# Group-normalised masked attention in two directions with output projection and residual

A Trainium2 kernel in raw Bass, and a series of changes to it. Each change is traced through the code, then its result is given.

`project` normalises the input by groups, splits inputs and weights into rounded F32R high and low parts, and writes the q, k and v projections to HBM. `attend` walks 32 heads as 16 pairs on one schedule that every compute engine follows: a prologue and then numbered slots with the steps `max`, `diagonal`, `shift`, `scores` and `values`. For each of 40 score tiles per head the tensor engine fills a PSUM bank, the vector engine adds the causal mask if the tile has a masked square, the scalar engine takes two exponentials, and the Pool or vector engine makes the low part for the value matmuls. Counting semaphores order the engines, and `count` and `taken` turn a tile number into the increment to wait for. Each head ends with an output projection in `rows_bank` and the residual add.

## The inputs

The reference program's inputs, by name, type and shape:

~~~text
x: float32 [2, 16, 128, 1024]
L0_conv_Wq_lb: float32 [8, 64, 1024]
L0_conv_Wk_lb: float32 [8, 64, 1024]
L0_conv_Wv_lb: float32 [8, 64, 1024]
L0_conv_Wq_la: float32 [8, 64, 1024]
L0_conv_Wk_la: float32 [8, 64, 1024]
L0_conv_Wv_la: float32 [8, 64, 1024]
L0_conv_Wo: float32 [1024, 1024]
~~~

## The kernel

This version passes the check below. Parts that the changes do not touch are left out, as marked.

~~~python
from contextlib import ExitStack
import concourse.bass as bass
from concourse import mybir
F32 = mybir.dt.float32
F32R = mybir.dt.float32r
BF16 = mybir.dt.bfloat16
ALU = mybir.AluOpType
ACT = mybir.ActivationFunctionType
AX = mybir.AxisListType
P = 128
B = 2
T = 2048
D = 1024
E = 64
HEADS = 8
KINDS = 2
LB, LA = 0, 1
G_HEADS = KINDS * B * HEADS
NC = D // P
NQ = 512
GROUP = 32
GN_EPS = 1e-5
SCALE = float(E) ** -0.5
MASKED = -1.0e30
def reached(eng, sem, value):
    if isinstance(value, int) and value <= 0:
        return
    eng.wait_ge(sem, value)
BLOCKS = 16
PAIR_BLOCKS = 8
V_RAWS = 4
TOK = T // P
V_TILES = PAIR_BLOCKS * (T // NQ)
TILES_KIND = V_TILES + TOK
HALF = T // 2
X_UNITS = 2 * NC
X_SLOTS = 4
X_PLACES = 12
FIRST_ORDER = (0, 1, 4, 5, 2, 3, 6, 7)
def project(nc, xT, wqk, wv, qk_h, qk_l, v_h, v_l):
    with ExitStack() as ctx:
        def sb(name, shape, dt=F32):
            return ctx.enter_context(nc.sbuf_tensor(name, shape, dt))
        def sem(name):
            return ctx.enter_context(nc.semaphore(name))
# ... lines 46 to 64 left out
        with nc.sbuf_tensor("x_first", [P, X_PLACES - X_SLOTS, HALF], F32) as x_first:
# ... lines 66 to 68 left out
        bank = [ctx.enter_context(nc.psum_tensor(f"proj{n}", [P, NQ], F32)) for n in range(8)]
# ... lines 70 to 96 left out
        def blocks(eng, final, body):
            turns = PAIR_BLOCKS // 2 - final
            with eng.Fori(1, turns) as m:
                for u in range(2):
                    body(2 * m + u, u, True)
            if final:
                for u in range(2):
                    body(2 * turns + u, u, False)
        def tile(b, kind, t):
            return (b * KINDS + kind) * TILES_KIND + t
        def raw(b, kind, n):
            return 2 + (b * KINDS + kind) * PAIR_BLOCKS + n
        def unit(b, h):
            return (h // 2, h % 2) if b == 0 else (h % NC, h // NC)
        def columns(half):
            return slice(half * HALF, (half + 1) * HALF)
        def place(b, h):
            return h % X_PLACES if b == 0 else h % X_SLOTS
        def staged(n):
            return xs[:, n, :] if n < X_SLOTS else x_first[:, n - X_SLOTS, :]
        def loads(b, again, h):
            if b == 0:
                return h // X_PLACES + 1
            return 2 + (again * X_UNITS + h) // X_SLOTS + 1
        def wait_x_low(eng, b, h):
            if b == 0:
                eng.wait_ge(x_low_pool, h + 1)
            elif h % 2 == 0:
                eng.wait_ge(x_low_pool, X_UNITS + h // 2 + 1)
            else:
                eng.wait_ge(x_low_dve, h // 2 + 1)
        block = ctx.enter_context(nc.Block())
        @block.sync
        def _(sp):
            def load_w(src, r):
                reached(sp, w_low, r)
                sp.dma_start(w_raw[:, :], src).then_inc(w_loaded, 16)
            def load_x(b, again, h):
                if b == 0 and h >= X_PLACES:
                    wait_x_low(sp, 0, h - X_PLACES)
                elif b == 1 and h < X_SLOTS:
                    sp.wait_ge(v_low, again * V_RAWS + h + 1)
                elif b == 1 and again:
                    wait_x_low(sp, 1, h - X_SLOTS)
                elif b == 1:
                    sp.wait_ge(x_counted, X_UNITS + h - X_SLOTS + 1)
                c, half = unit(b, h)
                sp.dma_start(staged(place(b, h)), xT[b, c][:, columns(half)]).then_inc(x_loaded[place(b, h)], 16)
            def load_v(b, kind):
                for k in range(V_RAWS):
                    if (b, kind) == (0, LA):
                        sp.wait_ge(x_counted, 2 * X_UNITS - X_SLOTS + k + 1)
                    elif kind == LA:
                        sp.wait_ge(v_low, 2 * V_RAWS + k + 1)
                    else:
                        wait_x_low(sp, b, X_UNITS - X_SLOTS + k)
                    sp.dma_start(xs[:, k, :], wv[kind, k]).then_inc(v_loaded[k], 16)
            def store(high, low, t, n):
                slot = t % 2
                for dst, stage, done, stored in ((high, stage_h, out_high, stored_h), (low, stage_l, out_low, stored_l)):
                    sp.wait_ge(done, n + 1)
                    sp.dma_start(dst, stage[:, slot, :].bitcast(F32)).then_inc(stored[slot], 16)
            def load_later(b, kind, n):
                later = (n + (kind * PAIR_BLOCKS + 2)) % BLOCKS
                load_w(wqk[bass.ds(later, 1)].rearrange("a p d -> (a p) d"), n + raw(b, kind, 0))
            def store_qk(b, kind, n, q, position):
                row = n // 4 * (B * 4) + n % 4 + (kind * 2 * B + b) * 4
                store(*(kept[bass.ds(row, 1), :, q * NQ:(q + 1) * NQ].rearrange("a p t -> (a p) t")
                        for kept in (qk_h, qk_l)), q, position)
# ... lines 166 to 171 left out
                    def one(n, u, more, b=b, kind=kind):
                        if more:
                            load_later(b, kind, n)
                        for q in range(T // NQ):
                            store_qk(b, kind, n, q, n * 4 + tile(b, kind, q))
# ... lines 177 to 205 left out
            for s in (*stored_h, *stored_l):
                sp.wait_ge(s, 16 * (B * KINDS * TILES_KIND // 2))
        def low_x(eng, b, h, done):
            c, half = unit(b, h)
            eng.wait_ge(x_high, b * X_UNITS + h + 1)
            eng.tensor_tensor(xl[:, c, columns(half)], staged(place(b, h)), xh[:, c, columns(half)].bitcast(F32),
                              ALU.subtract).then_inc(done, 1)
        @block.gpsimd
        def _(pool):
            for h in range(X_UNITS):
                low_x(pool, 0, h, x_low_pool)
            for h in range(0, X_UNITS, 2):
                low_x(pool, 1, h, x_low_pool)
        @block.tensor
        def _(pe):
            products = ((wh, xh), (wh, xl), (wl, xh))
            def product(t, c, of):
                u, q = t // 4, t % 4
                for w, x in of:
                    last = nc.tensor.matmul(bank[t][:, :], w[:, u, c, :], x[:, c, q * NQ:(q + 1) * NQ],
                                            start=(c == 0 and w is wh and x is xh), stop=(c == NC - 1 and w is wl))
                return last
            def sum_mean(k, chunks):
                pe.wait_ge(channel_ready, k + 1)
                reached(pe, var_ready, k)
                nc.tensor.matmul(bank[7][:, chunks], average[:, :], channel[:, chunks, 0],
                                 start=True, stop=True).then_inc(mean_summed, 1)
            def sum_var(k, chunks):
                pe.wait_ge(spread_ready, k + 1)
                nc.tensor.matmul(bank[7][:, NC + chunks.start:NC + chunks.stop], average[:, :], spread[:, chunks],
                                 start=True, stop=True).then_inc(var_summed, 1)
# ... lines 237 to 256 left out
            def first_blocks_again():
                pe.wait_ge(w_low, raw(1, LB, 0))
                for at, t in enumerate(FIRST_ORDER):
                    pe.wait_ge(out_low, tile(1, LB, 0) - 8 + t + 1)
                    for c in range(NC):
                        if at % 4 == 0:
                            wait_x_low(pe, 1, at // 4 * NC + c)
                        last = product(t, c, products)
                    last.then_inc(tile_done, 1)
            pe.wait_ge(average_ready, 5)
            for b in range(B):
                for kind in range(KINDS):
# ... lines 269 to 288 left out
                    for t in range(TOK):
# ... lines 290 to 304 left out
                        last.then_inc(tile_done, 1)
        def split_block(eng, high, u, r, freed):
            reached(eng, tile_done, freed)
            if high:
                eng.wait_ge(w_loaded, r * 16 + 16)
                eng.activation(wh[:, u, :, :], w_raw[:, :].rearrange("p (c e) -> p c e", c=NC),
                               ACT.Copy).then_inc(w_high, 1)
            else:
                eng.wait_ge(w_high, r + 1)
                eng.tensor_tensor(wl[:, u, :, :], w_raw[:, :].rearrange("p (c e) -> p c e", c=NC),
                                  wh[:, u, :, :].bitcast(F32), ALU.subtract).then_inc(w_low, 1)
        def split_v(eng, high, b, kind):
            reached(eng, tile_done, tile(b, kind, 0))
            for k in range(V_RAWS):
# ... lines 319 to 326 left out
                else:
                    eng.wait_ge(v_high, r * V_RAWS + k + 1)
                    eng.tensor_tensor(vl[:, cs, :], src, vh[:, cs, :].bitcast(F32),
                                      ALU.subtract).then_inc(v_low, 1)
        def high_out(eng, t, n):
            slot = t % 2
            eng.wait_ge(tile_done, n + 1)
            reached(eng, stored_h[slot], n // 2 * 16)
            reached(eng, out_low, n - 1)
            eng.activation(stage_h[:, slot, :], bank[t % 8][:, :], ACT.Copy).then_inc(out_high, 1)
        def low_out(eng, t, n):
            slot = t % 2
            eng.wait_ge(out_high, n + 1)
            reached(eng, stored_l[slot], n // 2 * 16)
            eng.tensor_tensor(stage_l[:, slot, :], bank[t % 8][:, :], stage_h[:, slot, :].bitcast(F32),
                              ALU.subtract).then_inc(out_low, 1)
        def weights_and_tiles(eng, high, b, between):
            part_out = high_out if high else low_out
            for kind in range(KINDS):
                def one(n, u, more, b=b, kind=kind):
                    for q in range(T // NQ):
                        part_out(eng, 4 * u + q, n * 4 + tile(b, kind, q))
                    if more:
                        split_block(eng, high, u, n + raw(b, kind, 0), n * 4 + tile(b, kind, 4))
# ... lines 351 to 366 left out
        AGAIN = {8: (0, 1), 9: (2, 3), 11: (4, 5), 12: (6, 7)}
        @block.scalar
        def _(act):
            def high_x(b, h):
                c, half = unit(b, h)
                if b == 0 and half == 0:
                    act.wait_ge(x_normal, c + 1)
                elif b == 0:
                    act.wait_ge(x_normal_act, c + 1)
                else:
                    act.wait_ge(x_normal, NC + h + 1)
                    act.wait_ge(tile_done, tile(0, LA, V_TILES + (half + 1) * TOK // 2))
                nc.scalar.activation(xh[:, c, columns(half)], staged(place(b, h)), ACT.Copy).then_inc(x_high, 1)
            def root(k, chunks):
                act.wait_ge(var_ready, k + 1)
                nc.scalar.activation(deviation[:, chunks], group_var[:, chunks],
                                     ACT.Sqrt).then_inc(deviation_ready, 1)
            def between_first(kind, at, t):
                if kind == LA and at == "before" and t == 5:
                    root(NC, slice(0, NC))
                if kind == LA and at == "before" and t in AGAIN:
                    for h in AGAIN[t]:
                        high_x(1, h)
            def between_second(kind, at, t):
                if at == "first" and t < 2:
                    for h in range(X_UNITS - 8 + 4 * t, X_UNITS - 4 + 4 * t):
                        high_x(1, h)
            for u in range(2):
                split_block(act, True, u, u, 0)
            for c in range(NC):
                root(c, slice(c, c + 1))
                act.wait_ge(offset_ready, c + 1)
                n = place(0, 2 * c + 1)
                nc.scalar.activation(staged(n), staged(n), ACT.Identity, bias=offset[:, c:c + 1],
# ... lines 401 to 406 left out
        def _(dve):
            def count_x(b, h):
                c, half = unit(b, h)
                n = place(b, h)
                dve.wait_ge(x_loaded[n], 16 * loads(b, False, h))
                for q in range(2):
                    last = nc.vector.bn_stats(stats[:, c, 2 * half + q, :], staged(n)[:, q * NQ:(q + 1) * NQ])
                last.then_inc(x_counted, 1)
            def gather(k, chunks, counted):
                dve.wait_ge(x_counted, counted)
                for c in range(chunks.start, chunks.stop):
                    last = nc.vector.bn_aggr(channel[:, c, :], stats[:, c, :, :])
                last.then_inc(channel_ready, 1)
            def centred(k, chunks):
                dve.wait_ge(mean_summed, k + 1)
                nc.vector.tensor_copy(group_mean[:, chunks], bank[7][:, chunks]).then_inc(dve_step, 1)
                dve.wait_ge(dve_step, 4 * k + 1)
                nc.vector.tensor_tensor(centre[:, chunks], channel[:, chunks, 0], group_mean[:, chunks],
                                        ALU.subtract).then_inc(dve_step, 1)
                dve.wait_ge(dve_step, 4 * k + 2)
                nc.vector.tensor_tensor(square[:, chunks], centre[:, chunks], centre[:, chunks],
                                        ALU.mult).then_inc(dve_step, 1)
                dve.wait_ge(dve_step, 4 * k + 3)
                nc.vector.tensor_tensor(spread[:, chunks], square[:, chunks], channel[:, chunks, 1],
                                        ALU.add).then_inc(spread_ready, 1)
            def variance(k, chunks):
                dve.wait_ge(var_summed, k + 1)
                nc.vector.tensor_scalar(group_var[:, chunks], bank[7][:, NC + chunks.start:NC + chunks.stop], GN_EPS,
                                        None, ALU.add).then_inc(var_ready, 1)
            def inverted(k, chunks):
                dve.wait_ge(deviation_ready, k + 1)
                nc.vector.reciprocal(inverse[:, chunks], deviation[:, chunks]).then_inc(dve_step, 1)
                dve.wait_ge(dve_step, 4 * k + 4)
            def normal_x(b, h):
                c, _ = unit(b, h)
                n = place(b, h)
                dve.wait_ge(x_loaded[n], 16 * loads(b, True, h))
                nc.vector.tensor_scalar(staged(n), staged(n), group_mean[:, c:c + 1], inverse[:, c:c + 1],
                                        ALU.subtract, ALU.mult).then_inc(x_normal, 1)
            def between_first(kind, at, t):
                if kind == LB and at == "before":
# ... lines 448 to 465 left out
            def between_second(kind, at, t):
                if at == "first" and t < 2:
                    for h in range(X_UNITS - 8 + 4 * t, X_UNITS - 4 + 4 * t):
                        if t:
                            normal_x(1, h)
                        if h % 2:
                            low_x(dve, 1, h, x_low_dve)
            nc.vector.memset(average[:, :], 0.0).then_inc(average_ready, 1)
            dve.wait_ge(average_ready, 1)
            for k in range(P // GROUP):
                part = slice(k * GROUP, (k + 1) * GROUP)
                nc.vector.memset(average[part, part], 1.0 / GROUP).then_inc(average_ready, 1)
            for h in range(2):
                count_x(0, h)
# ... lines 480 to 482 left out
            for c in range(NC):
# ... lines 484 to 490 left out
                inverted(c, chunk)
                nc.vector.tensor_scalar(offset[:, chunk], group_mean[:, chunk], inverse[:, chunk], -1.0,
                                        ALU.mult, ALU.mult).then_inc(offset_ready, 1)
                normal_x(0, 2 * c)
                if c + 1 < NC:
                    gather(c + 1, slice(c + 1, c + 2), 2 * c + 4)
            weights_and_tiles(dve, False, 0, between_first)
            weights_and_tiles(dve, False, 1, between_second)
STAGES = T // NQ
S_TILES = 40
M_UNITS = 40
AHEAD = 4
P_PLACES = 5
SCORE_BANKS = 3
TURN_BANKS = 2
M_AHEAD = 23
PAIRS = G_HEADS // 2
RR = T // 16
JP = 8
OP_PIECES = 24
DIAGONAL_SLOT = {2: 4, 3: 17, 0: 22, 1: 30}
SHIFT_SLOT = {2: 7, 3: 19, 0: 24, 1: 32}
LEAVE_SLOT = {3: 0, 0: 7, 1: 12, 2: 24}
DIVIDE_SLOT = {3: 1, 0: 9, 1: 14, 2: 26}
ROUND_SLOT = {("high", 0): 4, ("high", 1): 5, ("low", 0): 6, ("low", 1): 7}
OP_SLOT = {n: (9, 23)[n // 12] + n % 12 for n in range(OP_PIECES)}
ADD_SLOT = {0: 21, 1: 35}
LOAD_TILE = (2, 5, 8, 11, 15)
LOW_DVE = (3,)
LOW_POOL = (0, 1, 2)
WO_UNITS = 16
WO_SLOT = {w: 12 + 3 * w // 2 for w in range(WO_UNITS)}
HIGH_DVE = ()
def score_tile(kind, t):
    s = 0
    while t >= 4 * (s + 1):
        t -= 4 * (s + 1)
        s += 1
    over = t - 4 * s
    qb, j = (s, t) if kind == LB else (STAGES - 1 - s, TOK - 1 - t)
    if over < 0:
        return s, t, qb, j, 0, NQ, None
    if kind == LB:
        return s, t, qb, j, over * P, NQ - over * P, over * P
    return s, t, qb, j, 0, NQ - over * P, NQ - (over + 1) * P
# ... lines 536 to 579 left out
def prologue():
    return ([("max", False, n) for n in range(4)] + [("diagonal", False, 0), ("shift", False, 0)]
            + [("max", False, n) for n in range(4, 12)] + [("diagonal", False, 1),
               ("shift", False, 1)]
            + [("max", False, n) for n in range(12, M_AHEAD)]
            + [("scores", False, t) for t in range(AHEAD)])
def attend(nc, x_res, wo, qk_h, qk_l, v_h, v_l, out):
    with ExitStack() as ctx:
        def sb(name, shape, dt=F32):
            return ctx.enter_context(nc.sbuf_tensor(name, shape, dt))
        def sem(name):
            return ctx.enter_context(nc.semaphore(name))
        q1 = sb("q1", [P, 2, T], F32R)
        q2 = sb("q2", [P, 2, T], F32R)
        k1 = sb("k1", [P, 2, T], F32R)
        k2 = sb("k2", [P, 2, T], F32R)
        VC = 3 * E + 1
        v = sb("v", [P, 2, TOK, VC], F32R)
        probs = sb("probs", [P, P_PLACES, NQ])
        p_high = sb("p_high", [P, P_PLACES, NQ], F32R)
        p_low = sb("p_low", [P, P_PLACES, NQ], F32R)
        acc_s = sb("acc_s", [P, NQ])
        inv_c = sb("inv_c", [E, NQ // 32])
        inv = sb("inv", [E, NQ])
        o_full = sb("o_full", [P, JP, RR])
        o_high = sb("o_high", [P, JP, RR], F32R)
        o_low = sb("o_low", [P, JP, RR], F32R)
        wo_h = sb("wo_h", [P, JP, D], F32R)
        wo_l = sb("wo_l", [P, JP, D], F32R)
        res = sb("res", [P, 2, NQ])
        part_max = sb("part_max", [P, 2, 4, 4])
        minus_max = sb("minus_max", [P, 2, 4], F32R)
        eye = sb("eye", [P, P], F32R)
        diagonal = sb("diagonal", [P, 4, P], F32R)
        below = sb("below", [P, P], F32R)
        beyond = sb("beyond", [P, P], F32R)
        def bank(name):
            return ctx.enter_context(nc.psum_tensor(name, [P, NQ], F32))
        scores = [bank(f"scores{n}") for n in range(SCORE_BANKS)]
        turning = [bank(f"turning{n}") for n in range(TURN_BANKS)]
        acc = [bank(f"acc{n}") for n in range(2)]
        rows_bank = bank("rows")
        first_loaded = [sem(f"first_loaded{p}") for p in range(2)]
        second_loaded = [sem(f"second_loaded{p}") for p in range(2)]
        v_loaded = [sem(f"v_loaded{p}") for p in range(2)]
        wo_loaded = [sem(f"wo_loaded{n}") for n in range(2)]
        wo_high = sem("wo_high")
        wo_split = sem("wo_split")
        res_loaded = [sem(f"res_loaded{n}") for n in range(2)]
        cleared = sem("cleared")
        eye_made = sem("eye_made")
        consts = sem("consts")
        max_scored = sem("max_scored")
        max_masked = sem("max_masked")
        max_read = sem("max_read")
        max_ready = sem("max_ready")
        diagonal_made = sem("diagonal_made")
        row_ready = sem("row_ready")
        shift_ready = sem("shift_ready")
        scored = sem("scored")
        score_masked = sem("score_masked")
        exp_done = sem("exp_done")
        high_act = sem("high_act")
        high_dve = sem("high_dve")
        low_pool = sem("low_pool")
        low_dve = sem("low_dve")
        weighed = sem("weighed")
        acc_copied = sem("acc_copied")
        divide_step = sem("divide_step")
        o_ready = sem("o_ready")
# ... lines 650 to 654 left out
        def pairs(eng, body):
            for i in range(PAIRS):
                after = i + 1 - (i + 1 == PAIRS)
                body(i, LB if i < PAIRS // 2 else LA,
                     None if i + 1 == PAIRS else LB if after < PAIRS // 2 else LA)
        def heads(eng, do):
            for step, _, n in prologue():
                do(step, LB, 0, 0, n)
            def pair(i, kind, then):
                for p in range(2):
                    of = kind if p == 0 else then
                    following = (i, 1) if p == 0 else (i + 1, 0)
                    has_before = p == 1 or not isinstance(i, int) or i > 0
                    for step, later, n in slots(of is not None, has_before):
                        if later:
                            do(step, of, *following, n)
                        else:
                            do(step, kind, i, p, n)
            pairs(eng, pair)
            for step in ("leave", "invert", "spread", "divide"):
                do(step, LA, PAIRS, 0, 3)
            for part, half in ROUND_SLOT:
                do("round " + part, None, PAIRS, 0, half)
            for half in range(2):
                for n in range(12 * half, 12 * half + 12):
                    do("project", None, PAIRS, 0, n)
                do("add", None, PAIRS, 0, half)
        places = {}
        def take_place(step, kind, i, p, n):
            if step in ("max", "shift"):
                places[step, 2 * i + p, n] = len(places)
        heads(None, take_place)
        taken_by = list(places)
        def turn_bank(step, i, p, n):
            return turning[places[step, 2 * i + p, n] % TURN_BANKS]
        def wait_turn(eng, step, i, p, n):
            place = places[step, 2 * i + p, n]
            if place >= TURN_BANKS:
                before, head, unit = taken_by[place - TURN_BANKS]
                if before == "max":
                    eng.wait_ge(max_read, head * M_UNITS + unit + 1)
                else:
                    eng.wait_ge(shift_ready, head * STAGES + unit + 1)
        def count(i, p, per_head, n):
            return i * (2 * per_head) + (p * per_head + n)
        def score_bank(i, p, n):
            return scores[count(i, p, S_TILES, n) % SCORE_BANKS]
        def taken(members, n):
            return n // 4 * len(members) + sum(m <= n % 4 for m in members)
        HIGH_ACT = tuple(m for m in range(4) if m not in HIGH_DVE)
        def wait_one(eng, sem, members, i, p, n):
            reached(eng, sem, count(i, p, S_TILES // 4 * len(members), taken(members, n)))
        def wait_high(eng, i, p, n):
            if n % 4 in HIGH_DVE:
                wait_one(eng, high_dve, HIGH_DVE, i, p, n)
            else:
                wait_one(eng, high_act, HIGH_ACT, i, p, n)
        def wait_low(eng, i, p, n):
            if n % 4 in LOW_DVE:
                wait_one(eng, low_dve, LOW_DVE, i, p, n)
            else:
                wait_one(eng, low_pool, LOW_POOL, i, p, n)
        def low_part(eng, done, kind, i, p, n):
            part = slice(0, score_tile(kind, n % S_TILES)[5])
            wait_high(eng, i, p, n)
            reached(eng, weighed, count(i, p, S_TILES, n - P_PLACES + 1))
            eng.tensor_tensor(p_low[:, n % P_PLACES, part], probs[:, n % P_PLACES, part],
                              p_high[:, n % P_PLACES, part].bitcast(F32), ALU.subtract).then_inc(done, 1)
        def first_head(i, p):
            return isinstance(i, int) and (i, p) == (0, 0)
        def put_diagonal(eng, i, p, n):
            eng.wait_ge(max_ready, count(i, p, STAGES, n + 1))
            reached(eng, row_ready, count(i, p, STAGES, n))
            eng.tensor_tensor(diagonal[:, :, :],
                              eye[:, :].bitcast(F32).rearrange("p (a q) -> p a q", a=1).broadcast_to([P, 4, P]),
                              minus_max[:, n % 2, :].rearrange("p (r a) -> p r a", a=1)
                              .bitcast(F32).broadcast_to([P, 4, P]), ALU.mult).then_inc(diagonal_made, 1)
        block = ctx.enter_context(nc.Block())
        @block.sync
        def _(sp):
            def load_head(i, p, kind, during=None):
                row = i + kind * PAIRS // 2
                def at(tile):
                    if during is not None:
                        sp.wait_ge(weighed, count(*during, S_TILES, tile))
                for dst, loaded, kept, key, tile in (
                        (q1[0:E], first_loaded, qk_h, False, LOAD_TILE[0]), (k1[0:E], first_loaded, qk_h, True, None),
# ... lines 742 to 751 left out
            def residual(g, half):
                reached(sp, stored[half], g * 16)
                sp.dma_start(res[:, half, :], x_res[bass.ds(g, 1)].rearrange("a p d -> (a p) d")
                             [:, half * NQ:(half + 1) * NQ]).then_inc(res_loaded[half], 16)
            def rows_out(g, half):
                sp.wait_ge(added, g * 2 + (half + 1))
                sp.dma_start(out[bass.ds(g, 1)].rearrange("a p d -> (a p) d")[:, half * NQ:(half + 1) * NQ],
                             res[:, half, :]).then_inc(stored[half], 16)
# ... lines 760 to 785 left out
        def _(pool):
            nc.gpsimd.memset(probs[:, 0, 0 * P:1 * P], 0.0).then_inc(eye_made, 1)
            nc.gpsimd.memset(probs[:, 0, 1 * P:2 * P], 0.0).then_inc(eye_made, 1)
            nc.gpsimd.memset(probs[:, 0, 2 * P:3 * P], 0.0).then_inc(eye_made, 1)
            pool.wait_ge(eye_made, 3)
            nc.gpsimd.affine_select(out=probs[:, 0, 0 * P:1 * P], in_=probs[:, 0, 0 * P:1 * P], compare_op=ALU.not_equal, fill=1.0,
# ... lines 792 to 807 left out
            def do(step, kind, i, p, n):
                if step == "scores" and n % 4 in LOW_POOL:
                    low_part(pool, low_pool, kind, i, p, n)
            heads(pool, do)
        @block.scalar
        def _(act):
            def do(step, kind, i, p, n):
                if step == "shift":
                    act.wait_ge(row_ready, count(i, p, STAGES, n + 1))
                    qb = n if kind == LB else STAGES - 1 - n
                    nc.scalar.activation(q2[E:E + 1, p, qb * NQ:(qb + 1) * NQ],
                                         turn_bank("shift", i, p, n)[E:E + 1, :],
                                         ACT.Copy).then_inc(shift_ready, 1)
                elif step == "scores":
                    s, at, _, _, _, cols, square = score_tile(kind, n)
                    if square is None:
                        act.wait_ge(scored, count(i, p, S_TILES, n + 1))
                    else:
                        act.wait_ge(score_masked, count(i, p, 4 * STAGES, at + 1))
                    wait_low(act, i, p, n - P_PLACES)
                    nc.scalar.activation(probs[:, n % P_PLACES, 0:cols], score_bank(i, p, n)[:, 0:cols], ACT.Exp,
                                         scale=SCALE).then_inc(exp_done, 1)
                    if n % 4 in HIGH_ACT:
                        reached(act, weighed, count(i, p, S_TILES, n - P_PLACES + 1))
                        nc.scalar.activation(p_high[:, n % P_PLACES, 0:cols], score_bank(i, p, n)[:, 0:cols], ACT.Exp,
                                             scale=SCALE).then_inc(high_act, 1)
                elif step == "leave":
                    tiles = -1 if n == 3 else 2 * (n + 1) * (n + 2) - 1
                    act.wait_ge(weighed, count(i, p, S_TILES, tiles + 1))
                    reached(act, o_ready, count(i, p, STAGES, -1 if n == 3 else n))
                    nc.scalar.activation(acc_s[:, :].rearrange("p (a j r) -> p a j r", a=2, j=JP),
                                         acc[n % 2][:, :].rearrange("p (r j a) -> p a j r", j=JP, a=2),
                                         ACT.Copy).then_inc(acc_copied, 1)
                elif step == "weights":
                    act.wait_ge(wo_loaded[n % 2], 16 * (n // 2 + 1))
                    nc.scalar.activation(wo_h[:, n // 2, (n % 2) * NQ:(n % 2 + 1) * NQ], res[:, n % 2, :],
                                         ACT.Copy).then_inc(wo_high, 1)
                elif step == "round high":
                    act.wait_ge(o_ready, count(i, p, STAGES, 0))
                    reached(act, projected, count(i, p, 2, -2))
                    js = slice(n * JP // 2, (n + 1) * JP // 2)
                    nc.scalar.activation(o_high[:, js, :], o_full[:, js, :], ACT.Copy).then_inc(o_high_ready, 1)
            heads(act, do)
        @block.vector
        def _(dve):
            dve.wait_ge(eye_made, 4)
            dve.wait_ge(consts, 2)
            for n, made in enumerate((eye, below, beyond)):
                nc.vector.tensor_copy(made[:, :], probs[:, 0, n * P:(n + 1) * P]).then_inc(consts, 1)
            dve.wait_ge(consts, 5)
            def divided(i, p, n):
                return count(i, p, 3 * STAGES, 3 * n) if n < 3 else count(i, p, 3 * STAGES, -3)
            def div_kind(kind, i, p, n):
                if n == 3 and p == 0 and isinstance(i, int) and i == PAIRS // 2:
                    return LB
                return kind
            def both_parts(kind, i, p, n):
                if n % 4 in HIGH_DVE:
                    cols = score_tile(kind, n % S_TILES)[5]
                    dve.wait_ge(exp_done, count(i, p, S_TILES, n + 1))
                    reached(dve, weighed, count(i, p, S_TILES, n - P_PLACES + 1))
                    nc.vector.tensor_copy(p_high[:, n % P_PLACES, 0:cols],
                                          probs[:, n % P_PLACES, 0:cols]).then_inc(high_dve, 1)
                if n % 4 in LOW_DVE:
                    low_part(dve, low_dve, kind, i, p, n)
            def do(step, kind, i, p, n):
                if step == "diagonal":
                    put_diagonal(dve, i, p, n)
                elif step == "max":
                    s, r, m, _, key, cols, square = max_unit(kind, n)
                    bank_of = turn_bank("max", i, p, n)
                    dve.wait_ge(max_scored, count(i, p, M_UNITS, n + 1))
                    if square is not None:
                        own = bank_of[:, square - key:square - key + P]
                        nc.vector.tensor_tensor(own, own, (beyond if kind == LB else below)[:, :].bitcast(F32),
                                                ALU.add).then_inc(max_masked, 1)
                        dve.wait_ge(max_masked, count(i, p, 4 * STAGES, 4 * s + r + 1))
                    at = r if kind == LB else 3 - r
                    nc.vector.tensor_reduce(part_max[:, s % 2, at, m:m + 1], bank_of[:, 0:cols],
                                            AX.X, ALU.max).then_inc(max_read, 1)
                    if r == 3 and m == s:
                        dve.wait_ge(max_read, count(i, p, M_UNITS, n + 1))
                        nc.vector.tensor_reduce(minus_max[:, s % 2, :], part_max[:, s % 2, :, 0:s + 1],
                                                AX.X, ALU.max, negate=True).then_inc(max_ready, 1)
                elif step == "scores":
                    s, at, _, _, col, _, square = score_tile(kind, n)
                    if square is not None:
                        dve.wait_ge(scored, count(i, p, S_TILES, n + 1))
                        own = score_bank(i, p, n)[:, square - col:square - col + P]
                        nc.vector.tensor_tensor(own, own, (below if kind == LB else beyond)[:, :].bitcast(F32),
                                                ALU.add).then_inc(score_masked, 1)
                    if n or p or not isinstance(i, int) or i:
                        both_parts(kind, i, p, n - 1)
                elif step == "values" and n == S_TILES - 1 - AHEAD:
                    if isinstance(i, int) and (i, p) == (PAIRS - 1, 1):
                        both_parts(kind, i, p, S_TILES - 1)
                elif step == "weights":
                    part = (slice(None), n // 2, slice((n % 2) * NQ, (n % 2 + 1) * NQ))
                    dve.wait_ge(wo_high, n + 1)
                    nc.vector.tensor_tensor(wo_l[part], res[:, n % 2, :], wo_h[part].bitcast(F32),
                                            ALU.subtract).then_inc(wo_split, 1)
                elif step == "invert":
                    done = count(i, p, STAGES, n + 1) if n < 3 else count(i, p, STAGES, 0)
                    steps = divided(i, p, n)
                    dve.wait_ge(acc_copied, done)
                    nc.vector.transpose(inv[:, :], acc_s[E:P, :]).then_inc(divide_step, 1)
                    dve.wait_ge(divide_step, steps + 1)
                    nc.vector.reciprocal(inv_c[:, :], inv[:, :].rearrange("e (b c) -> e b c", c=32)[:, :, 0]
# ... lines 916 to 932 left out
                elif step == "round low":
                    dve.wait_ge(o_high_ready, count(i, p, 2, n - 1))
                    js = slice(n * JP // 2, (n + 1) * JP // 2)
                    nc.vector.tensor_tensor(o_low[:, js, :], o_full[:, js, :], o_high[:, js, :].bitcast(F32),
                                            ALU.subtract).then_inc(o_low_ready, 1)
                elif step == "add":
                    half = n
                    dve.wait_ge(projected, count(i, p, 2, half - 1))
                    dve.wait_ge(res_loaded[half], 16 * count(i, p, 1, 0))
                    nc.vector.tensor_tensor(res[:, half, :], rows_bank[:, :], res[:, half, :],
                                            ALU.add).then_inc(added, 1)
            heads(dve, do)
        @block.tensor
        def _(pe):
            pe.wait_ge(consts, 5)
            def do(step, kind, i, p, n):
                if step == "max":
                    _, _, _, qc, key, cols, _ = max_unit(kind, n)
                    if n == 0:
                        pe.wait_ge(first_loaded[p], 64 * (i + 1))
                    wait_turn(pe, "max", i, p, n)
                    to = turn_bank("max", i, p, n)
                    nc.tensor.matmul(to[:, 0:cols], q1[:, p, qc * P:(qc + 1) * P],
                                     k1[:, p, key:key + cols], start=True, stop=True).then_inc(max_scored, 1)
                elif step == "shift":
                    if first_head(i, p) and n == 0:
                        pe.wait_ge(cleared, 10)
                    pe.wait_ge(diagonal_made, count(i, p, STAGES, n + 1))
                    wait_turn(pe, "shift", i, p, n)
                    nc.tensor.matmul(turn_bank("shift", i, p, n)[:, :], v[:, 0, 0, E:E + 1].broadcast_to([P, P]), diagonal[:, :, :],
                                     start=True, stop=True).then_inc(row_ready, 1)
                elif step == "scores":
                    s, at, qb, j, col, cols, _ = score_tile(kind, n)
                    if n == 0:
                        pe.wait_ge(second_loaded[p], 32 * (i + 1))
                    if at == 0:
                        pe.wait_ge(shift_ready, count(i, p, STAGES, s + 1))
                    wait_high(pe, i, p, n - SCORE_BANKS)
                    keys = slice(j * P, (j + 1) * P)
                    queries = slice(qb * NQ + col, qb * NQ + col + cols)
                    to = score_bank(i, p, n)
                    nc.tensor.matmul(to[:, 0:cols], k1[:, p, keys], q1[:, p, queries], start=True, stop=False)
                    nc.tensor.matmul(to[:, 0:cols], k2[:, p, keys], q2[:, p, queries],
                                     start=False, stop=True).then_inc(scored, 1)
                elif step == "values":
                    s, at, _, j, col, cols, _ = score_tile(kind, n)
                    first, final = at == 0, at == 4 * (s + 1) - 1
                    if n == 0:
                        pe.wait_ge(v_loaded[p], 32 * (i + 1))
                    if first:
                        reached(pe, acc_copied, count(i, p, STAGES, s - 1))
                    wait_low(pe, i, p, n)
                    high, low = p_high[:, n % P_PLACES, 0:cols], p_low[:, n % P_PLACES, 0:cols]
                    sums = acc[s % 2]
                    nc.tensor.matmul(sums[:, col:col + cols], v[:, p, j, 0:P], high, start=first, stop=False,
                                     skip_group_check=True)
                    nc.tensor.matmul(sums[0:E + 1, col:col + cols], v[:, p, j, P:VC], high, start=False,
                                     stop=False, skip_group_check=True)
                    nc.tensor.matmul(sums[:, col:col + cols], v[:, p, j, 0:P], low, start=False, stop=final,
                                     skip_group_check=True).then_inc(weighed, 1)
                elif step == "project":
                    half, piece = n // 12, n % 12
                    if n == 0:
                        pe.wait_ge(o_low_ready, count(i, p, 2, 0))
                    if piece == 0:
                        reached(pe, added, count(i, p, 2, half - 2))
                    cols = slice(half * NQ, (half + 1) * NQ)
                    products = [(j, o, w) for j in range(JP)
                                for o, w in ((o_high, wo_h), (o_high, wo_l), (o_low, wo_h))]
                    for k in range(piece * 2, piece * 2 + 2):
                        j, o, w = products[k]
                        last = nc.tensor.matmul(rows_bank[:, :], o[:, j, :], w[:, j, cols],
                                                start=(k == 0), stop=(k == 23))
                    if piece == 11:
                        last.then_inc(projected, 1)
            heads(pe, do)
def build(nc, xT, x_res, wqk, wv, wo, qk_h, qk_l, v_h, v_l, out):
    project(nc, xT, wqk, wv, qk_h, qk_l, v_h, v_l)
    attend(nc, x_res, wo, qk_h, qk_l, v_h, v_l, out)
def kernel(**inputs):
# ... lines 1013 to 1015 left out
    def f32(a):
        return np.asarray(a)
# ... lines 1018 to 1032 left out
    ins = {k: nc.dram_tensor(k, a.shape, F32, kind="ExternalInput").ap() for k, a in arrays.items()}
    qk_h, qk_l = (nc.dram_tensor(name, (G_HEADS, P, T), F32, kind="Internal").ap() for name in ("qk_h", "qk_l"))
    v_h, v_l = (nc.dram_tensor(name, (G_HEADS, P, TOK, E), F32, kind="Internal").ap() for name in ("v_h", "v_l"))
    out = nc.dram_tensor("out", (G_HEADS, P, D), F32, kind="ExternalOutput").ap()
# ... lines 1037 to 1041 left out
~~~

## The check

Each version is built for the chip and then run in the instruction-level simulator with its race detector on. The run must end, and the outputs must be finite and agree with the reference within bounds. A version can fail by a data race (a PSUM bank conflict among them), a semaphore race, a deadlock, NaN or inf, wrong values, a read of memory that it has not written, or a refusal by the build. The simulator fills memory that was never written with NaN and refuses most reads of bytes that still belong to an earlier tile.

## Change 1, to the kernel above

This one passes the check and is taken as given; a later change starts from it.

~~~diff
--- before.py
+++ after.py
@@ -865,9 +865,9 @@
                 if n % 4 in HIGH_DVE:
                     cols = score_tile(kind, n % S_TILES)[5]
                     dve.wait_ge(exp_done, count(i, p, S_TILES, n + 1))
-                    reached(dve, weighed, count(i, p, S_TILES, n - P_PLACES + 1))
-                    nc.vector.tensor_copy(p_high[:, n % P_PLACES, 0:cols],
-                                          probs[:, n % P_PLACES, 0:cols]).then_inc(high_dve, 1)
+                    reached(dve, weighed, count(i, p, S_TILES, n - 3))
+                    nc.vector.tensor_copy(p_high[:, n % 4, 0:cols],
+                                          probs[:, n % 4, 0:cols]).then_inc(high_dve, 1)
                 if n % 4 in LOW_DVE:
                     low_part(dve, low_dve, kind, i, p, n)
             def do(step, kind, i, p, n):
~~~

## Change 2, on top of change 1

~~~diff
--- before.py
+++ after.py
@@ -499,17 +499,14 @@
 STAGES = T // NQ
 S_TILES = 40
 M_UNITS = 40
-AHEAD = 4
-P_PLACES = 5
-SCORE_BANKS = 3
-TURN_BANKS = 2
+AHEAD = 3
 M_AHEAD = 23
 PAIRS = G_HEADS // 2
 RR = T // 16
 JP = 8
 OP_PIECES = 24
 DIAGONAL_SLOT = {2: 4, 3: 17, 0: 22, 1: 30}
-SHIFT_SLOT = {2: 7, 3: 19, 0: 24, 1: 32}
+SHIFT_SLOT = {2: 6, 3: 19, 0: 24, 1: 32}
 LEAVE_SLOT = {3: 0, 0: 7, 1: 12, 2: 24}
 DIVIDE_SLOT = {3: 1, 0: 9, 1: 14, 2: 26}
 ROUND_SLOT = {("high", 0): 4, ("high", 1): 5, ("low", 0): 6, ("low", 1): 7}
@@ -595,9 +592,9 @@
         k2 = sb("k2", [P, 2, T], F32R)
         VC = 3 * E + 1
         v = sb("v", [P, 2, TOK, VC], F32R)
-        probs = sb("probs", [P, P_PLACES, NQ])
-        p_high = sb("p_high", [P, P_PLACES, NQ], F32R)
-        p_low = sb("p_low", [P, P_PLACES, NQ], F32R)
+        probs = sb("probs", [P, 4, NQ])
+        p_high = sb("p_high", [P, 4, NQ], F32R)
+        p_low = sb("p_low", [P, 4, NQ], F32R)
         acc_s = sb("acc_s", [P, NQ])
         inv_c = sb("inv_c", [E, NQ // 32])
         inv = sb("inv", [E, NQ])
@@ -615,8 +612,8 @@
         beyond = sb("beyond", [P, P], F32R)
         def bank(name):
             return ctx.enter_context(nc.psum_tensor(name, [P, NQ], F32))
-        scores = [bank(f"scores{n}") for n in range(SCORE_BANKS)]
-        turning = [bank(f"turning{n}") for n in range(TURN_BANKS)]
+        scores = [bank(f"scores{n}") for n in range(2)]
+        turning = [bank(f"turning{n}") for n in range(3)]
         acc = [bank(f"acc{n}") for n in range(2)]
         rows_bank = bank("rows")
         first_loaded = [sem(f"first_loaded{p}") for p in range(2)]
@@ -686,19 +683,17 @@
         heads(None, take_place)
         taken_by = list(places)
         def turn_bank(step, i, p, n):
-            return turning[places[step, 2 * i + p, n] % TURN_BANKS]
+            return turning[places[step, 2 * i + p, n] % 3]
         def wait_turn(eng, step, i, p, n):
             place = places[step, 2 * i + p, n]
-            if place >= TURN_BANKS:
-                before, head, unit = taken_by[place - TURN_BANKS]
+            if place >= 3:
+                before, head, unit = taken_by[place - 3]
                 if before == "max":
                     eng.wait_ge(max_read, head * M_UNITS + unit + 1)
                 else:
                     eng.wait_ge(shift_ready, head * STAGES + unit + 1)
         def count(i, p, per_head, n):
             return i * (2 * per_head) + (p * per_head + n)
-        def score_bank(i, p, n):
-            return scores[count(i, p, S_TILES, n) % SCORE_BANKS]
         def taken(members, n):
             return n // 4 * len(members) + sum(m <= n % 4 for m in members)
         HIGH_ACT = tuple(m for m in range(4) if m not in HIGH_DVE)
@@ -717,9 +712,9 @@
         def low_part(eng, done, kind, i, p, n):
             part = slice(0, score_tile(kind, n % S_TILES)[5])
             wait_high(eng, i, p, n)
-            reached(eng, weighed, count(i, p, S_TILES, n - P_PLACES + 1))
-            eng.tensor_tensor(p_low[:, n % P_PLACES, part], probs[:, n % P_PLACES, part],
-                              p_high[:, n % P_PLACES, part].bitcast(F32), ALU.subtract).then_inc(done, 1)
+            reached(eng, weighed, count(i, p, S_TILES, n - 3))
+            eng.tensor_tensor(p_low[:, n % 4, part], probs[:, n % 4, part],
+                              p_high[:, n % 4, part].bitcast(F32), ALU.subtract).then_inc(done, 1)
         def first_head(i, p):
             return isinstance(i, int) and (i, p) == (0, 0)
         def put_diagonal(eng, i, p, n):
@@ -824,12 +819,12 @@
                         act.wait_ge(scored, count(i, p, S_TILES, n + 1))
                     else:
                         act.wait_ge(score_masked, count(i, p, 4 * STAGES, at + 1))
-                    wait_low(act, i, p, n - P_PLACES)
-                    nc.scalar.activation(probs[:, n % P_PLACES, 0:cols], score_bank(i, p, n)[:, 0:cols], ACT.Exp,
+                    wait_low(act, i, p, n - 4)
+                    nc.scalar.activation(probs[:, n % 4, 0:cols], scores[n % 2][:, 0:cols], ACT.Exp,
                                          scale=SCALE).then_inc(exp_done, 1)
                     if n % 4 in HIGH_ACT:
-                        reached(act, weighed, count(i, p, S_TILES, n - P_PLACES + 1))
-                        nc.scalar.activation(p_high[:, n % P_PLACES, 0:cols], score_bank(i, p, n)[:, 0:cols], ACT.Exp,
+                        reached(act, weighed, count(i, p, S_TILES, n - 3))
+                        nc.scalar.activation(p_high[:, n % 4, 0:cols], scores[n % 2][:, 0:cols], ACT.Exp,
                                              scale=SCALE).then_inc(high_act, 1)
                 elif step == "leave":
                     tiles = -1 if n == 3 else 2 * (n + 1) * (n + 2) - 1
@@ -893,7 +888,7 @@
                     s, at, _, _, col, _, square = score_tile(kind, n)
                     if square is not None:
                         dve.wait_ge(scored, count(i, p, S_TILES, n + 1))
-                        own = score_bank(i, p, n)[:, square - col:square - col + P]
+                        own = scores[n % 2][:, square - col:square - col + P]
                         nc.vector.tensor_tensor(own, own, (below if kind == LB else beyond)[:, :].bitcast(F32),
                                                 ALU.add).then_inc(score_masked, 1)
                     if n or p or not isinstance(i, int) or i:
@@ -967,10 +962,13 @@
                         pe.wait_ge(second_loaded[p], 32 * (i + 1))
                     if at == 0:
                         pe.wait_ge(shift_ready, count(i, p, STAGES, s + 1))
-                    wait_high(pe, i, p, n - SCORE_BANKS)
+                    if (n - 2) % 4 in HIGH_ACT:
+                        wait_one(pe, high_act, HIGH_ACT, i, p, n - 2)
+                    else:
+                        reached(pe, exp_done, count(i, p, S_TILES, n - 1))
                     keys = slice(j * P, (j + 1) * P)
                     queries = slice(qb * NQ + col, qb * NQ + col + cols)
-                    to = score_bank(i, p, n)
+                    to = scores[n % 2]
                     nc.tensor.matmul(to[:, 0:cols], k1[:, p, keys], q1[:, p, queries], start=True, stop=False)
                     nc.tensor.matmul(to[:, 0:cols], k2[:, p, keys], q2[:, p, queries],
                                      start=False, stop=True).then_inc(scored, 1)
@@ -982,7 +980,7 @@
                     if first:
                         reached(pe, acc_copied, count(i, p, STAGES, s - 1))
                     wait_low(pe, i, p, n)
-                    high, low = p_high[:, n % P_PLACES, 0:cols], p_low[:, n % P_PLACES, 0:cols]
+                    high, low = p_high[:, n % 4, 0:cols], p_low[:, n % 4, 0:cols]
                     sums = acc[s % 2]
                     nc.tensor.matmul(sums[:, col:col + cols], v[:, p, j, 0:P], high, start=first, stop=False,
                                      skip_group_check=True)
~~~

The change sets `AHEAD` to 3, uses four places for `probs`, `p_high` and `p_low`, two `scores` banks and three `turning` banks, and moves the stage 2 shift to slot 6. Two things are to be checked: whether the tensor engine's wait before rewriting `scores[n % 2]` covers all readers of tile `n - 2`, and whether the `weighed` and `wait_low` waits protect each place across four tiles.

`HIGH_DVE = ()` makes `HIGH_ACT` (0, 1, 2, 3), so before tile n the tensor engine always runs `wait_one(pe, high_act, HIGH_ACT, i, p, n - 2)`. `taken` gives n - 1, which counts tiles up to n - 2. The second Exp of a tile raises `high_act`. The first Exp stands before it, and for a masked tile both follow `score_masked`, raised by the vector engine's add. The Trainium skill's PSUM page makes the scalar queue strict FIFO and completes matmuls in program order. A head has 40 tiles, so `n % 2` alternates across heads too. Every reader is covered.

Place `n % 4` of `probs` is read by `low_part`, and `wait_low(act, i, p, n - 4)` precedes its rewrite. `p_high` and `p_low` are rewritten once `weighed` counts n - 3, raised by the last value matmul of tile n - 4; those matmuls themselves follow that tile's `wait_low`. So each place is free.

With `AHEAD` at 3, scores lead values by three tiles, so these waits look back to work already queued. Tile 12 belongs to slot 9, after the shift in slot 6. The banks total 2 + 3 + 2 + 1 = 8.

Verdict: it passes the check.

Result: the version passed the check.

## Change 3, on top of change 2

~~~diff
--- before.py
+++ after.py
@@ -634,7 +634,6 @@
         row_ready = sem("row_ready")
         shift_ready = sem("shift_ready")
         scored = sem("scored")
-        score_masked = sem("score_masked")
         exp_done = sem("exp_done")
         high_act = sem("high_act")
         high_dve = sem("high_dve")
@@ -814,11 +813,8 @@
                                          turn_bank("shift", i, p, n)[E:E + 1, :],
                                          ACT.Copy).then_inc(shift_ready, 1)
                 elif step == "scores":
-                    s, at, _, _, _, cols, square = score_tile(kind, n)
-                    if square is None:
-                        act.wait_ge(scored, count(i, p, S_TILES, n + 1))
-                    else:
-                        act.wait_ge(score_masked, count(i, p, 4 * STAGES, at + 1))
+                    cols = score_tile(kind, n)[5]
+                    act.wait_ge(scored, count(i, p, S_TILES, n + 1))
                     wait_low(act, i, p, n - 4)
                     nc.scalar.activation(probs[:, n % 4, 0:cols], scores[n % 2][:, 0:cols], ACT.Exp,
                                          scale=SCALE).then_inc(exp_done, 1)
@@ -885,12 +881,6 @@
                         nc.vector.tensor_reduce(minus_max[:, s % 2, :], part_max[:, s % 2, :, 0:s + 1],
                                                 AX.X, ALU.max, negate=True).then_inc(max_ready, 1)
                 elif step == "scores":
-                    s, at, _, _, col, _, square = score_tile(kind, n)
-                    if square is not None:
-                        dve.wait_ge(scored, count(i, p, S_TILES, n + 1))
-                        own = scores[n % 2][:, square - col:square - col + P]
-                        nc.vector.tensor_tensor(own, own, (below if kind == LB else beyond)[:, :].bitcast(F32),
-                                                ALU.add).then_inc(score_masked, 1)
                     if n or p or not isinstance(i, int) or i:
                         both_parts(kind, i, p, n - 1)
                 elif step == "values" and n == S_TILES - 1 - AHEAD:
@@ -957,7 +947,7 @@
                     nc.tensor.matmul(turn_bank("shift", i, p, n)[:, :], v[:, 0, 0, E:E + 1].broadcast_to([P, P]), diagonal[:, :, :],
                                      start=True, stop=True).then_inc(row_ready, 1)
                 elif step == "scores":
-                    s, at, qb, j, col, cols, _ = score_tile(kind, n)
+                    s, at, qb, j, col, cols, square = score_tile(kind, n)
                     if n == 0:
                         pe.wait_ge(second_loaded[p], 32 * (i + 1))
                     if at == 0:
@@ -970,6 +960,9 @@
                     queries = slice(qb * NQ + col, qb * NQ + col + cols)
                     to = scores[n % 2]
                     nc.tensor.matmul(to[:, 0:cols], k1[:, p, keys], q1[:, p, queries], start=True, stop=False)
+                    if square is not None:
+                        nc.tensor.matmul(to[:, square - col:square - col + P], eye[:, :],
+                                         (below if kind == LB else beyond)[:, :], start=False, stop=False)
                     nc.tensor.matmul(to[:, 0:cols], k2[:, p, keys], q2[:, p, queries],
                                      start=False, stop=True).then_inc(scored, 1)
                 elif step == "values":
~~~

The causal mask is now added to `scores` by a matmul of `eye` with `below` or `beyond`, replacing the vector engine's add and the semaphore `score_masked`. Two things are to be checked: whether the mask matmul accumulates the same values into the same columns of the open group, and whether the `scored` wait alone orders both exponentials after the masked sum.

The mask matmul has `eye` as stationary operand and `below` or `beyond` as moving operand, so its product is that mask block unchanged. `MASKED = -1.0e30` is finite, so the zeros of `eye` give zeros and no NaN. Its columns start at `square - col`: 0 for `LB`, and `cols` - 128 for `LA`, always inside `0:cols`. The `k1` matmul with `start=True` has just written `0:cols`. By the Trainium skill's PSUM page, a later matmul without the start flag adds where the written bit is set. The mask and then the `k2` product therefore accumulate in the columns that the vector engine's add used. `pe.wait_ge(consts, 5)` puts the three constants before all of this.

Only the `k2` matmul raises `scored`. Matmuls complete in program order, so `scored` at n + 1 covers the `k1` and mask matmuls of tile n as well. Both Exp instructions stand behind that wait. The vector engine no longer touches `scores`, so the bank has one writer and one reading engine. The rewrite by tile n + 2 waits for `high_act` of tile n, raised by the second Exp. The order is complete.

Verdict: it passes the check.

Result: the version passed the check.

## Change 4, on top of change 2

~~~diff
--- before.py
+++ after.py
@@ -814,11 +814,8 @@
                                          turn_bank("shift", i, p, n)[E:E + 1, :],
                                          ACT.Copy).then_inc(shift_ready, 1)
                 elif step == "scores":
-                    s, at, _, _, _, cols, square = score_tile(kind, n)
-                    if square is None:
-                        act.wait_ge(scored, count(i, p, S_TILES, n + 1))
-                    else:
-                        act.wait_ge(score_masked, count(i, p, 4 * STAGES, at + 1))
+                    cols = score_tile(kind, n)[5]
+                    act.wait_ge(scored, count(i, p, S_TILES, n + 1))
                     wait_low(act, i, p, n - 4)
                     nc.scalar.activation(probs[:, n % 4, 0:cols], scores[n % 2][:, 0:cols], ACT.Exp,
                                          scale=SCALE).then_inc(exp_done, 1)
~~~

The scalar engine now waits on `scored` for every score tile, where it formerly waited on `score_masked` for tiles with a masked square. Two things are to be checked: whether both exponentials read `scores[n % 2]` only after the vector engine's mask add, and whether the tensor engine's next write to that bank is ordered after that add.

Tile 0 of the first head has `over` = 0, so `square` is 0 and the vector engine adds the mask into `scores[0]` after `dve.wait_ge(scored, count(i, p, S_TILES, n + 1))`, that is, `scored` at 1. The scalar engine now also waits for `scored` at 1, then for `wait_low` of tile -4, which asks nothing. Its first Exp reads `scores[0][:, 0:512]`. The add still raises `score_masked`, but the scalar engine does not wait for it here.

One increment therefore releases two engines onto one bank in all 128 partitions, with no order between them. The Trainium skill's PSUM page calls this a bank collision that hardware does not arbitrate, and the exponentials can also take unmasked scores. That is a race at tile 0.

The tensor engine rewrites `scores[0]` for tile 2 after `high_act` reaches 1. That count follows both exponentials of tile 0, but they no longer follow the add, so the rewrite is not ordered after the add either. This second fault lies two tiles on, behind those exponentials, so the collision at tile 0 is met first.

Verdict: it fails with a data race.

Result: the version failed with a data race.

~~~text
PsumBankConflict: PSUM bank conflict (core 0): Activation READ(scores0) and the earlier DVE WRITE(scores0) both use PSUM bank 0, partitions 0-31, and nothing orders them: the earlier instruction is DVE instruction #461 and engine Activation is only synchronized with DVE instructions through #456. Two engines may not access one 2048-byte PSUM bank within the same 32-partition quadrant at the same time, reads included and whether or not their bytes overlap (here partitions 0-127 on DVE and 0-127 on Activation): the bank is one single-ported RAM per partition and the hardware does not arbitrate. On trn2 the NEFF runs to completion and NRT reports TRAINIUM_NC_ERROR_TYPE_PSUM_COLLISION (NRT_EXEC_COMPLETED_WITH_ERR, code 1004), a colliding read can return corrupted data and a colliding Activation or DVE write is mostly dropped; measured for every pairing of a PE write, an Activation read or write and a DVE read or write in one block, clean across quadrants and across banks. Order the two with a semaphore wait, or put them on different banks. (neuron-cc's scheduler fences such pairs, in a pass concourse does not run; Tile serializes the accesses to each PSUM bank.)
[cut]
~~~
